# A change to a kernel

A Trainium2 kernel in raw Bass. Each change is traced through the code before it is run; then its result is given, and at the end why.

## The inputs

The reference program's inputs, by name, type and shape:

~~~text
x: float32 [8, 256, 256]
ctx_512: float32 [8, 1601, 64]
L0_xattn_Wq: float32 [2048, 256]
L0_xattn_w_kc_q: float32 [16, 128, 192]
L0_xattn_w_kc_kv: float32 [16, 128, 64]
L0_xattn_W_qr: float32 [16, 192, 64]
L0_xattn_W_kr: float32 [16, 64, 64]
L0_xattn_Wo: float32 [256, 2048]
L0_ffn_W_r: float32 [256, 1]
L0_ffn_b_r: float32 [1]
L0_ffn_W1: float32 [256, 1024]
L0_ffn_b1: float32 [1024]
L0_ffn_W2: float32 [1024, 256]
L0_ffn_b2: float32 [256]
L0_ffn_position_ids: int32 [4, 512]
L0_ffn_cache_position: int32 [512]
L1_xattn_Wq: float32 [256, 256]
L1_xattn_Wkv_expand: float32 [512, 64]
L1_xattn_Wout: float32 [256, 256]
L1_ffn_Wg: float32 [256, 8]
L1_ffn_W1: float32 [8, 256, 352]
L1_ffn_W3: float32 [8, 256, 352]
L1_ffn_W2: float32 [8, 352, 256]
L1_ffn_sw1: float32 [256, 352]
L1_ffn_sw3: float32 [256, 352]
L1_ffn_sw2: float32 [352, 256]
~~~

## The kernel

This version passes the check below. Parts that the changes do not touch are left out, as marked.

~~~python
from contextlib import ExitStack
import numpy as np
import concourse.bass as bass
from concourse import mybir
ALU = mybir.AluOpType
ACT = mybir.ActivationFunctionType
F32 = mybir.dt.float32
F16 = mybir.dt.float16
BF16 = mybir.dt.bfloat16
U32 = mybir.dt.uint32
AX = mybir.AxisListType
P = 128
BF_NP = mybir.dt.np(BF16)
B, S, D = 8, 256, 256
L = 1601
ST = S // P
NT = B * ST
DK = D // P
H0, K0, DC, DCQ, R0 = 16, 128, 64, 192, 64
LT = -(-L // P)
# ... lines 21 to 56 left out
def phase_prepare(nc, ctx, t, keep):
    def sb(name, shape, dt=F32):
        return ctx.enter_context(nc.sbuf_tensor(name, shape, dt))
    def sem(name):
        return new_semaphore(nc, name)
# ... lines 62 to 81 left out
    kv, xh, xl = keep["kv"], keep["xh"], keep["xl"]
# ... lines 83 to 128 left out
    with nc.Block() as block:
        @block.sync
        def _(sp):
# ... lines 132 to 137 left out
            def load_context(b):
# ... lines 139 to 141 left out
                sp.dma_start(kv[0:LLAST, b, LT - 1, :], t["ctx_512"][b, (LT - 1) * P:L, :]).then_inc(in_k[b], 16)
# ... lines 143 to 167 left out
            sp.dma_start(t["m_scr"].rearrange("g p c -> p g c"),
                         mzero.unsqueeze(1).broadcast_to([P, NP0, PQ])).then_inc(m_cleared, 16)
# ... lines 170 to 197 left out
        def _(pool):
            nc.gpsimd.memset(kv[:, :, LT - 1, :], 0.0).then_inc(kv_zeroed, 1)
# ... lines 200 to 202 left out
            for b in range(POOL_TURNS):
# ... lines 204 to 208 left out
                nc.gpsimd.tensor_tensor(r[:, :, h:DC], kv[:, b, :, 0:h], sink[:, :, h:DC],
# ... lines 210 to 212 left out
                nc.gpsimd.tensor_tensor(kv[:, b], kv[:, b], cosk[:], ALU.mult).then_inc(kv_turned, 1)
                pool.wait_ge(kv_turned, b + 1)
                nc.gpsimd.tensor_tensor(kv[:, b], kv[:, b], r[:], ALU.add).then_inc(roped, 1)
            pool.wait_ge(roped, POOL_TURNS)
            pool.wait_ge(amax_ready, B)
            nc.gpsimd.partition_all_reduce(aall[:], amax[:], P, bass.bass_isa.ReduceOp.max
# ... lines 219 to 300 left out
        def _(act):
            act.wait_ge(consts, 3)
            for h in range(H0):
# ... lines 304 to 308 left out
                nc.scalar.activation(w2[:, h, :], psA[h % 4][:, 0:DK * DCQ], ACT.Copy).then_inc(a_done, 1)
# ... lines 310 to 312 left out
            def x_high(g):
                n = D_XT + g
                act.wait_ge(d_full, n + 1)
                nc.scalar.activation(xh[:, :, 256 * g:256 * (g + 1)],
                                     psD[n % 4][:].rearrange("p (c s) -> p c s", c=DK), ACT.Copy
                                     ).then_inc(xh_done, 1)
            def split(h):
                for out, rows in pieces(h, 0):
                    nc.scalar.activation(out, rows, ACT.Copy, scale=w_scale[:, h:h + 1]).then_inc(w_high, 1)
# ... lines 322 to 325 left out
            for g in range(H0 // 2):
                n = A_RT + g
                act.wait_ge(a_full, n + 1)
                nc.scalar.activation(rT[:, 2 * g:2 * g + 2, :].rearrange("r h c -> r (h c)"),
                                     psA[n % 4][0:R0, :], ACT.Copy).then_inc(a_done, 1)
# ... lines 331 to 336 left out
            for g in range(N_M):
# ... lines 338 to 345 left out
                nc.scalar.activation(m[:, 2 * g:2 * g + 2, :, :].rearrange("p h e d -> p (h e d)"),
                                     psD[n % 4][0:HALF, 0:4 * DC], ACT.Copy).then_inc(m_done, 1)
            for g in range(H0 // 2):
                n = A_WOT + g
                act.wait_ge(a_full, n + 1)
                nc.scalar.activation(woT[:, 2 * g:2 * g + 2, :].rearrange("k h e -> k (h e)"),
                                     psA[n % 4][:, :], ACT.Copy).then_inc(a_done, 1)
# ... lines 353 to 356 left out
            for g in range(N_VO):
                n = D_VO + g
                act.wait_ge(d_full, n + 1)
                nc.scalar.activation(wvo[:, 2 * g:2 * g + 2, :].rearrange("p g e -> p (g e)"),
                                     psD[n % 4][:, :], ACT.Copy).then_inc(vo_done, 1)
            nc.scalar.activation(warm[:], eps[:], ACT.Exp)
        @block.vector
        def _(dve):
# ... lines 365 to 369 left out
            def top_of(b):
                dve.wait_ge(in_k[b], 32)
                nc.vector.tensor_reduce(amax[:, b:b + 1], kv[:, b], AX.XY, ALU.max,
# ... lines 373 to 384 left out
            def turn_context(b):
                half, r = DC // 2, rot[1]
                nc.vector.tensor_tensor(r[:, :, 0:half], kv[:, b, :, half:DC], sink[:, :, 0:half], ALU.mult)
                link(nc.vector.tensor_tensor(r[:, :, half:DC], kv[:, b, :, 0:half], sink[:, :, half:DC], ALU.mult))
                link(nc.vector.tensor_tensor(kv[:, b], kv[:, b], cosk[:], ALU.mult))
                link(nc.vector.tensor_tensor(kv[:, b], kv[:, b], r[:], ALU.add))
# ... lines 391 to 403 left out
            dve.sem_inc(var_ready, 1)
# ... lines 405 to 412 left out
            nc.vector.tensor_scalar(nsum[:, 0:H0], psD[0][:, 0:H0], 1e-30, None, ALU.add).then_inc(wsum_done, 1)
            dve.wait_ge(wnorm_ready, 1)
            link(nc.vector.reciprocal(w_scale[:], w_norm[:]))
            link(nc.vector.tensor_scalar(w_scale[:], w_scale[:], W_TOP, None, ALU.mult))
            dve.sem_inc(wscale_ready, 1)
# ... lines 418 to 429 left out
            link(nc.vector.tensor_scalar(bound[:], bound[:], 4.0 * D, 1e-30, ALU.mult, ALU.add))
            dve.sem_inc(b2_ready, 1)
            dve.wait_ge(aall_ready, 1)
            kscale = keep["kscale"]
            link(nc.vector.tensor_reduce(ktop[:], aall[:], AX.X, ALU.max))
            link(nc.vector.tensor_scalar(ktop[:], ktop[:], 1e-30, TURN_GROWTH / QK_TOP, ALU.add, ALU.mult))
            link(nc.vector.reciprocal(kscale[:], ktop[:]))
            link(nc.vector.tensor_copy(keep["k_unscale"][:], ktop[:]))
            dve.wait_ge(bound_ready, 1)
            link(nc.vector.reciprocal(bound[:], bound[:]))
# ... lines 440 to 442 left out
            nc.vector.tensor_tensor(
                m[:], m[:], m_scale[0:HALF, :].unsqueeze(2).unsqueeze(3).broadcast_to([HALF, H0, 2, DC]),
                ALU.mult).then_inc(m_scaled, 1)
            link(nc.vector.tensor_scalar(keep["qk_scale"][:], keep["qscale"][:], kscale[:, 0:1], None, ALU.mult))
            link(nc.vector.reciprocal(keep["qk_scale"][:], keep["qk_scale"][:]))
            for b in range(POOL_TURNS + 1, B):
                turn_context(b)
# ... lines 450 to 461 stand in the diff
        return ctx.enter_context(nc.sbuf_tensor(name, shape, dt))
    def sem(name):
        return new_semaphore(nc, name)
# ... lines 465 to 473 left out
    vb = sb("c_vb", [P, LT, 2 * DC + 1], F16)
    ident16 = keep["ident16"]
    kv, kscale = keep["kv"], keep["kscale"]
# ... lines 477 to 485 left out
    rest = [sb(f"c_rest{i}", [P, 4 * S if i < 3 else S], F16) for i in range(4)]
    exp_scale = [sb(f"c_exp_scale{i}", [P, 1]) for i in range(AHEAD)]
# ... lines 488 to 494 stand in the diff
    psV = ctx.enter_context(nc.psum_tensor("c_psV", [P, 512], F32))
    psK = [psS[i // 2][:, (i % 2) * 512:(i % 2 + 1) * 512].bitcast(F16) for i in range(4)]
    FIRST = 7
    KEYS = [(b, lo, hi) for b in range(B) for lo, hi in ((0, FIRST), (FIRST, LT))]
# ... lines 499 to 507 left out
    rest_done = sem("rest_done")
    pv_done = sem("pv_done")
# ... lines 510 to 515 stand in the diff
    in_v = [sem(f"in_v{g}") for g in range(4)]
    in_kkm = [sem(f"in_kkm{c}") for c in range(len(CHUNKS))]
    N = B * H0
# ... lines 519 to 521 left out
    def refill_x(queue, b):
        for i, part in enumerate((xh, xl)):
            queue.dma_start(xb[:, i], part[:, :, bass.ds(b * S, S)]).then_inc(in_xb, 16)
    def refill_maxima(queue, b, c):
        c0, w = CHUNKS[c]
        queue.dma_start(kkm[:, c0:c0 + w], KK1[:, bass.ds(b * L + c0, w)]).then_inc(in_kkm[c], 16)
    def refill_scores(queue, b, g):
        c0, c1 = GROUPS[g][0] * P, min(GROUPS[g][1] * P, L)
        for part, rows in ((kk1, slice(0, P)), (kk2, slice(DC, P))):
            queue.dma_start(part[rows, c0:c1], KK1[rows, bass.ds(b * L + c0, c1 - c0)]).then_inc(in_kk[g], 16)
    def refill_values(queue, b, g):
        lo, hi = GROUPS[g]
        queue.dma_start(vb[:, lo:hi, :], V[:, bass.ds(b, 1), lo:hi, :].rearrange("p o t w -> p (o t) w")
                     ).then_inc(in_v[g], 16)
    with nc.Block() as block:
        @block.sync
        def _(sp):
# ... lines 539 to 550 left out
            for p in range(2):
# ... lines 552 to 557 left out
                if p == 0:
                    for g in range(4):
                        refill_scores(sp, 0, g)
                    sp.wait_ge(v_low, 1)
                    sp.wait_ge(v_ones, B)
                    for g in range(4):
                        refill_values(sp, 0, g)
# ... lines 565 to 571 stand in the diff
                    refill_scores(sp, last, 2)
                    sp.wait_ge(s_full, 4 * n + 4)
                    refill_scores(sp, last, 3)
# ... lines 575 to 588 left out
                if last is not None and u == 3:
                    sp.wait_ge(pv_done, 4 * n + 5)
                    refill_values(sp, last, 0)
                    sp.wait_ge(pv_done, 4 * n + 6)
# ... lines 593 to 602 left out
                if last is not None and u == 2:
                    sp.wait_ge(s_full, 4 * (n + 1) + 2)
                    refill_scores(sp, last, 1)
# ... lines 606 to 617 stand in the diff
                    for u in range(AHEAD):
                        step(b * H0 + j * AHEAD + u, b * NP0 + j * (AHEAD // 2) + (AHEAD + u) // 2, u, last, x)
                with sp.Fori(0, H0 // AHEAD - 2) as j:
                    four(j)
                four(H0 // AHEAD - 2, x=following)
                four(H0 // AHEAD - 1, last=following)
# ... lines 624 to 635 stand in the diff
            sp.wait_ge(in_wR, 16 * (N // 2 + 3))
            for g in range(4):
                sp.wait_ge(in_kk[g], 32 * (B + 1))
# ... lines 639 to 642 left out
            sp.wait_ge(in_m, 16 * (N // 2 + 3))
        @block.tensor
        def _(pe):
# ... lines 646 to 653 left out
            def q_first(p, e, maxima_of=None):
                if e == 0:
                    pe.wait_ge(in_xb, 32 * (p // NP0) + 32)
                    pe.wait_ge(in_wA, 16 * (p + 1))
                    if not isinstance(p, int) or p > 0:
# ... lines 659 to 673 left out
            def maxima(n, p, k, slot):
# ... lines 675 to 677 left out
                if k == 1 and not (isinstance(n, int) and n == 0):
                    pe.wait_ge(shift_done, n)
                if not (isinstance(n, int) and n == 0 and k < ST):
# ... lines 681 to 686 left out
            def scores(n, g, slot, part=None):
# ... lines 688 to 691 left out
                for k in range(k0, k1):
                    one, i = divmod(k, hi - lo)
                    src, mov = ((kk1, q1), (kk2, q2))[one]
                    r = P if lo + i < LT - 1 else LLAST
# ... lines 696 to 699 left out
                    mm.then_inc(s_full, 1)
            def values(n, g, part=None):
# ... lines 702 to 709 stand in the diff
                for i in range(lo + t0, lo + t1):
                    r = P if i < LT - 1 else LLAST
                    for st in range(ST):
                        c0 = (i - lo) * S + st * P
                        pe.matmul(psV[:, st * W:(st + 1) * W], high[0:r, c0:c0 + P],
                                  vb[0:r, i, :],
                                  start=(i == 0 and st == 0), stop=False, skip_group_check=True)
                        mm = pe.matmul(psV[:, st * W + DC:(st + 1) * W], rest[g][0:r, c0:c0 + P],
                                       vb[0:r, i, DC:W],
                                       start=False, stop=(i == LT - 1), skip_group_check=True)
                if lo + t1 == hi:
                    mm.then_inc(pv_done, 1)
            def turn_keys(n):
                b, lo, hi = KEYS[n]
                pe.wait_ge(v_low, b + 1)
                if n >= 4:
                    pe.wait_ge(k1_done, n - 3)
                for i in range(lo, hi):
                    r = P if i < LT - 1 else LLAST
# ... lines 729 to 731 left out
            pe.sem_inc(pv_done, 4)
# ... lines 733 to 786 left out
            with pe.Fori(0, N // AHEAD) as j:
# ... lines 788 to 825 left out
        def _(act):
            def q_high(p, slot):
                act.wait_ge(qk_full, p + 1)
                for u in range(2):
                    rows = slice(u * DC, (u + 1) * DC)
                    nc.scalar.activation(q1[slot + u][rows, :], psQ[rows, S:2 * S], ACT.Copy).then_inc(qh_done, 1)
            def q_other(p, slot):
                act.wait_ge(qh_done, 4 * p + 2)
                for u in range(2):
                    rows, other = slice(u * DC, (u + 1) * DC), slice((1 - u) * DC, (2 - u) * DC)
                    nc.scalar.activation(q1[slot + u][other, :], q1[slot + u][rows, :], ACT.Copy).then_inc(qh_done, 1)
            def shift_copy(n, slot):
                act.wait_ge(shift_full, n + 1)
                for st in range(ST):
                    last = nc.scalar.activation(q2[slot][0:2 * SHIFT_ROWS, st * P:(st + 1) * P],
                                                shiftT[st * 2 * SHIFT_ROWS:(st + 1) * 2 * SHIFT_ROWS, :], ACT.Copy)
                last.then_inc(shift_done, 1)
            def exp(n, g, slot):
                lo, hi = GROUPS[g]
                r = P if hi < LT else LLAST
# ... lines 846 to 848 left out
                act.wait_ge(pv_done, 4 * n + g + 1)
                nc.scalar.activation(prob[g][0:r, 0:w], psS[g % 2][0:r, 0:w], ACT.Exp, bias=keep["ln1024"][0:r, :],
                                     scale=exp_scale[slot][0:r, :]).then_inc(exp_done, 1)
            def v_top(b):
                nc.scalar.activation(V[:, b, :, DC:2 * DC], kv[:, b], ACT.Copy, scale=kscale[:, 0:1]
                                     ).then_inc(v_high, 1)
            def keys_copy(n):
                b, lo, hi = KEYS[n]
                w = min(hi * P, L) - lo * P
                act.wait_ge(kt_full, n + 1)
# ... lines 859 to 864 stand in the diff
            keys_copy(1)
            v_top(4)
# ... lines 867 to 885 left out
            with act.Fori(0, N // AHEAD) as j:
                for u in range(AHEAD):
# ... lines 888 to 892 left out
                    exp(n, 3, u)
                    exp(n + 1, 0, (u + 1) % AHEAD)
# ... lines 895 to 900 stand in the diff
                dve.wait_ge(qA_full, p + 1)
                if not isinstance(p, int) or p > 0:
# ... lines 903 to 909 left out
            def add_first(p):
                dve.wait_ge(turnA, 3 * p + 3)
                nc.vector.tensor_tensor(roped[:, 0:2, :].rearrange("p e s -> p (e s)"), psQ[:],
                                        ropeB[:, 0:2, :].rearrange("p e s -> p (e s)"), ALU.add).then_inc(ropedA, 1)
# ... lines 914 to 922 left out
            def add_second(p):
                dve.wait_ge(turnR, 3 * p + 3)
                nc.vector.tensor_tensor(roped[:, 2, :], psQ[:, 0:S], ropeB[:, 2, :], ALU.add).then_inc(ropedR, 1)
# ... lines 926 to 931 left out
            def reduce_max(n, k):
# ... lines 933 to 937 left out
                nc.vector.tensor_reduce(mxp[:, st, c:c + 1], psM[:, st, 0:CHUNKS[c][1]], AX.X,
                                        ALU.max).then_inc(mx_done, 1)
            def scale_of(n, slot):
                nc.vector.tensor_scalar(exp_scale[slot][:], keep["qk_scale"][:, bass.ds(head(n), 1)], 1.0, None,
                                        ALU.mult).then_inc(mx_joined, 1)
            def join(n):
                dve.wait_ge(mx_done, PASSES * (n + 1))
                nc.vector.tensor_reduce(mx, mxp[:], AX.X, ALU.max).then_inc(mx_joined, 1)
                dve.wait_ge(mx_joined, 2 * n + 2)
                if not isinstance(n, int) or n > 0:
                    dve.wait_ge(shift_full, n)
                m = mx.unsqueeze(2).broadcast_to([P, ST, SHIFT_ROWS])
# ... lines 950 to 955 left out
            def v_rest(b):
                dve.wait_ge(v_high, b + 1)
# ... lines 958 to 972 stand in the diff
            dve.wait_ge(zeroed, AHEAD)
            dve.wait_ge(in_tab, 32)
# ... lines 975 to 994 left out
            reduce_max(0, 5)
            v_rest(6)
# ... lines 997 to 1003 stand in the diff
            turn_second(1)
            cos_second(1)
# ... lines 1006 to 1009 left out
            with dve.Fori(0, N // AHEAD) as j:
                for u in range(AHEAD):
# ... lines 1012 to 1024 left out
                    for k in range(2, 6):
                        reduce_max(n + 2, k)
                    if u % 2 == 0:
# ... lines 1028 to 1039 stand in the diff
        @block.gpsimd
        def _(pool):
            def rest_of(n, g):
                lo, hi = GROUPS[g]
                r, w = P if hi < LT else LLAST, (hi - lo) * S
                pool.wait_ge(exp_done, 4 * n + g + 3)
                pool.wait_ge(in_v[g], 16 * (n // H0) + 16)
# ... lines 1047 to 1065 stand in the diff
        def sb(name, shape, dt=F32):
            return ctx.enter_context(nc.sbuf_tensor(tag + name, shape, dt))
        def sem(name):
            return new_semaphore(nc, tag + name)
# ... lines 1070 to 1090 left out
    def vector(self, dve):
# ... lines 1092 to 1099 left out
        dve.sem_inc(self.var_ready, 1)
        dve.wait_ge(self.root_ready, 1)
        rstd_refined(nc, link, self.rstd[:], self.root[:], self.agg, self.tmp[:])
        dve.sem_inc(self.rstd_ready, 1)
# ... lines 1104 to 1129 left out
    def scalar_columns(self, act):
        nc = self.nc
        for g in range(NT // 2):
            act.wait_ge(self.full, g + 1)
            nc.scalar.activation(self.xT[:, :, 256 * g:256 * (g + 1)],
                                 self.banks[g % len(self.banks)][:].rearrange("p (c s) -> p c s", c=DK),
                                 ACT.Copy).then_inc(self.done, 1)
CAP = 64
# ... lines 1138 to 1143 left out
def phase_project0_ffn0(nc, ctx, t, keep, x, xn):
    def sb(name, shape, dt=F32):
        return ctx.enter_context(nc.sbuf_tensor("e_" + name, shape, dt))
    def sem(name):
        return new_semaphore(nc, "e_" + name)
    G = H0 // 2
    acc, wvo, ident = keep["acc"], keep["wvo"], keep["ident"]
# ... lines 1151 to 1178 left out
    y = sb("y", [P, SEL_T, D])
    spare = sb("spare", [P, 1])
    ps = [ctx.enter_context(nc.psum_tensor(f"e_ps{i}", [P, 512], F32)) for i in range(8)]
# ... lines 1182 to 1188 stand in the diff
    b_full, count_done, sel_ready, cum_full = sem("b_full"), sem("count_done"), sem("sel_ready"), sem("cum_full")
    pick_ready = sem("pick_ready")
    g_full, g_done, g_last, pt_full, pt_done = sem("g_full"), sem("g_done"), sem("g_last"), sem("pt_full"), sem("pt_done")
# ... lines 1192 to 1199 left out
    with nc.Block() as block:
# ... lines 1201 to 1220 left out
        def _(dve):
# ... lines 1222 to 1228 left out
            def add_rows(b):
                if b == 0:
                    dve.wait_ge(in_x, 16)
                for s in range(ST):
                    j = ST * b + s
                    dve.wait_ge(o_full, j + 1)
                    nc.vector.tensor_tensor(x[:, j, :], x[:, j, :], psO[s][:, 0:D], ALU.add).then_inc(o_done, 1)
# ... lines 1236 to 1253 left out
            def logits(b):
                dve.wait_ge(root_ready, b + 1)
                rs, tm, var = pair(rstd, b), pair(tmp, b), agg[:, ST * b:ST * b + ST, 1]
                link(nc.vector.reciprocal(rs, pair(root, b)))
                link(nc.vector.tensor_tensor(tm, rs, rs, ALU.mult))
                link(nc.vector.scalar_tensor_tensor(out=tm, in0=var, scalar=EPS, in1=tm, op0=ALU.add, op1=ALU.mult))
                link(nc.vector.tensor_scalar(tm, tm, -0.5, 1.5, ALU.mult, ALU.add))
                link(nc.vector.tensor_tensor(rs, rs, tm, ALU.mult))
                dve.wait_ge(raw_done, ST * b + ST)
                for s in range(ST):
                    j = ST * b + s
                    nc.vector.tensor_scalar(wcol[:, j:j + 1], raw[:, j:j + 1], rstd[:, j:j + 1], br[:, 0:1],
                                            ALU.mult, ALU.add).then_inc(wcol_ready, 1)
# ... lines 1267 to 1270 left out
            def select(b):
# ... lines 1272 to 1286 left out
                link(nc.vector.scalar_tensor_tensor(out=pair(base, b), in0=pair(left, b), scalar=OUT_OF_RANGE,
                                                    in1=pair(base, b), op0=ALU.mult, op1=ALU.add))
            def choose(b):
                dve.wait_ge(cum_full, b + 1)
                link(nc.vector.tensor_tensor(pair(slot, b), pair(psC, b), pair(base, b), ALU.add))
                nc.vector.tensor_tensor(pick[:, ST * b:ST * b + ST, :],
                                        pair(slot, b).unsqueeze(2).broadcast_to([P, ST, P]),
                                        iota[:].unsqueeze(1).broadcast_to([P, ST, P]),
                                        ALU.is_equal).then_inc(pick_ready, 1)
            nc.vector.memset(eps[:], EPS).then_inc(eps_made, 1)
# ... lines 1297 to 1303 stand in the diff
                    scale_batch(dve, nc.vector, b + 1)
                add_rows(b)
# ... lines 1306 to 1316 left out
            for j in range(NT):
                nc.vector.scalar_tensor_tensor(out=x[:, j, :], in0=xn[:, j, :], scalar=left[:, j:j + 1],
                                               in1=x[:, j, :], op0=ALU.mult, op1=ALU.add).then_inc(kept, 1)
            dve.wait_ge(kept, NT)
            dve.wait_ge(in_w, 64)
            for k in range(SEL_T + 1):
                if k < SEL_T:
                    dve.wait_ge(y_full, k + 1)
                    nc.vector.tensor_tensor(y[:, k, :], ps[k][:, 0:D], b2[:], ALU.add).then_inc(y_done, 1)
                for j in range(max(k - 1, 0) * TPS, k * TPS):
                    dve.wait_ge(b2_full, j + 1)
                    nc.vector.scalar_tensor_tensor(out=x[:, j, :], in0=ps[4 + j % 4][:, 0:D],
                                                   scalar=gate[:, j:j + 1], in1=x[:, j, :],
                                                   op0=ALU.mult, op1=ALU.add).then_inc(b2_done, 1)
        @block.tensor
        def _(pe):
            def turn(b):
                for s in range(ST):
                    pe.wait_ge(cs_ready, ST * b + s + 1)
                    for half in range(2):
                        if b > 0:
                            pe.wait_ge(t_done, 4 * (b - 1) + 2 * s + half + 1)
                        for g in range(4):
                            h = 2 * (4 * half + g)
                            mm = pe.transpose(psT[2 * s + half][:, g * P:(g + 1) * P],
                                              acc[b % 2][:, s, h:h + 2, :].rearrange("p h d -> p (h d)"), ident)
# ... lines 1343 to 1350 left out
            def spread(b):
# ... lines 1352 to 1354 left out
                for s in range(ST):
                    j = ST * b + s
                    mm = pe.transpose(psB[:, (b % 2) * S + s * P:(b % 2) * S + (s + 1) * P],
                                      wcol[:, j:j + 1].broadcast_to([P, P]), ident)
# ... lines 1359 to 1389 left out
            for b in range(B):
                turn(b)
                project(b, 0)
                if b == 1:
                    pe.wait_ge(ones_made, 2)
# ... lines 1395 to 1435 left out
        def _(act):
            def columns(b, s):
                for half in range(2):
# ... lines 1439 to 1441 left out
                    nc.scalar.activation(cT[s][:, 4 * half:4 * half + 4, :].rearrange("p g c -> p (g c)"),
                                         psT[2 * s + half][:], ACT.Copy, scale=keep["k_unscale"][:, 0:1]
# ... lines 1444 to 1448 left out
            act.wait_ge(eps_made, 2)
# ... lines 1450 to 1456 left out
            for k in range(SEL_T - 1):
                act.wait_ge(g_full, k + 1)
                nc.scalar.activation(xgT[:, :, k * P:(k + 1) * P],
                                     ps[k][:, 0:DK * P].rearrange("p (c s) -> p c s", c=DK),
                                     ACT.Copy).then_inc(g_done, 1)
            for g in range(NT // 4):
                act.wait_ge(pt_full, g + 1)
                nc.scalar.activation(pickT[:, 4 * g:4 * g + 4, :].rearrange("p j c -> p (j c)"), ps[4 + g][:],
                                     ACT.Copy).then_inc(pt_done, 1)
# ... lines 1466 to 1472 left out
NH = P // HD
# ... lines 1474 to 1476 left out
def phase_qkv1(nc, ctx, t, x, xn, xT, qT, kT, v, vm):
    def sb(name, shape, dt=F32):
        return ctx.enter_context(nc.sbuf_tensor("f_" + name, shape, dt))
    def sem(name):
        return new_semaphore(nc, "f_" + name)
# ... lines 1482 to 1495 left out
    with nc.Block() as block:
# ... lines 1497 to 1558 left out
        def _(act):
            norm.scalar_root(act)
            act.wait_ge(a_full, 1)
            nc.scalar.activation(wkvT[:], psA[0][0:DC, :], ACT.Copy).then_inc(a_done, 1)
            for g in range(NQ):
                act.wait_ge(a_full, 2 + g)
                nc.scalar.activation(cT[:, g * 512:(g + 1) * 512], psA[(1 + g) % 3][0:DC, :],
                                     ACT.Copy).then_inc(a_done, 1)
            act.wait_ge(a_full, 2 + NQ)
            nc.scalar.activation(wqT[:].rearrange("p c e -> p (c e)"), psA[(1 + NQ) % 3][:],
                                 ACT.Copy).then_inc(a_done, 1)
            for e in range(DK):
                for g in range(NQ):
                    n = 2 + NQ + e * NQ + g
                    act.wait_ge(a_full, n + 1)
                    nc.scalar.activation(kT[:, e, g * 512:(g + 1) * 512], psA[n % 3][:],
                                         ACT.Copy).then_inc(a_done, 1)
# ... lines 1576 to 1589 left out
def phase_attention1(nc, ctx, t, x, qT, kT, v, vm):
    def sb(name, shape, dt=F32):
        return ctx.enter_context(nc.sbuf_tensor("g_" + name, shape, dt))
    def sem(name):
        return new_semaphore(nc, "g_" + name)
# ... lines 1595 to 1606 left out
    rec = sb("rec", [P, ST * NH])
# ... lines 1608 to 1622 left out
    pv_done = sem("pv_done")
# ... lines 1624 to 1638 left out
    with nc.Block() as block:
        @block.sync
        def _(sp):
# ... lines 1642 to 1646 left out
            def queries(b, u):
                sp.dma_start(q[u][:], qT[:, :, bass.ds(b * S, S)]).then_inc(in_q[u], 16)
# ... lines 1649 to 1657 left out
        def _(pool):
# ... lines 1659 to 1672 left out
            with pool.Fori(0, B // 2) as j:
                for u in range(2):
# ... lines 1675 to 1677 left out
                    pool.wait_ge(pv_done, UNITS * b + 2)
                    values(nxt(b), 1 - u)
        @block.tensor
        def _(pe):
# ... lines 1682 to 1705 left out
            def values(b, k, u):
# ... lines 1707 to 1724 left out
                mm.then_inc(pv_done, 1)
# ... lines 1726 to 1747 left out
            pe.sem_inc(t_full, 1)
            pe.sem_inc(pv_done, 2)
# ... lines 1750 to 1777 left out
        def _(act):
# ... lines 1779 to 1790 left out
            def copy_r(b, hh):
# ... lines 1792 to 1794 left out
                nc.scalar.activation(rT[:], psX[:, 0:S], ACT.Copy).then_inc(r_copied, 1)
            act.sem_inc(exp_done, 1)
            act.sem_inc(r_copied, 1)
# ... lines 1798 to 1815 left out
        def _(dve):
            def maxima(b, k):
# ... lines 1818 to 1822 left out
                nc.vector.tensor_reduce(bias[k % 2][:, 0:nh], psS[k % 2][:].rearrange("p (h k) -> p h k", h=nh),
                                        AX.X, ALU.max, negate=True).then_inc(bias_ready, 1)
            def drain_t(b, k):
                n = UNITS * b + k
                dve.wait_ge(t_full, n + 2)
                dve.wait_ge(pv_done, n + 1)
                nc.vector.tensor_copy(pT[k % 2][:], psT[:]).then_inc(pt_done, 1)
            def reciprocals(b, hh):
                n = HH * b + hh
                dve.wait_ge(exp_done, UNITS * b + 3 * hh + 4)
                nc.vector.reciprocal(rec[:], sums[:, hh, :]).then_inc(r_chain, 1)
                dve.wait_ge(r_chain, n + 1)
                nc.vector.tensor_copy(recx[:].rearrange("p s h w -> p (s h) w"),
                                      rec[:].unsqueeze(2).broadcast_to([P, ST * NH, HD])).then_inc(r_ready, 1)
            def normalise(b, hh):
                n = HH * b + hh
                dve.wait_ge(r_copied, n + 2)
                dve.wait_ge(pv_done, UNITS * b + 3 * hh + 5)
                nc.vector.tensor_tensor(oT[hh][:], psO[:, 0:S], rT[:], ALU.mult).then_inc(o_done, 1)
            def add(b):
                dve.wait_ge(p_full, b + 1)
                rows = x[:, bass.ds(b * ST, ST), :]
                nc.vector.tensor_tensor(rows, rows, psX[:].rearrange("p (s d) -> p s d", s=ST),
                                        ALU.add).then_inc(p_done, 1)
            dve.wait_ge(wo_full, 1)
            nc.vector.tensor_copy(woT[:].rearrange("p c e -> p (c e)"), psX[:]).then_inc(wo_done, 1)
            dve.sem_inc(pt_done, 1)
            dve.sem_inc(o_done, 1)
            dve.sem_inc(p_done, 1)
# ... lines 1852 to 1880 left out
def phase_moe(nc, ctx, t, x, rows, xT):
    def sb(name, shape, dt=F32):
        return ctx.enter_context(nc.sbuf_tensor("m_" + name, shape, dt))
    def sem(name):
        return new_semaphore(nc, "m_" + name)
# ... lines 1886 to 1937 left out
    sent = [sem(f"m_sent{i}") for i in range(2)]
# ... lines 1939 to 1949 left out
    with nc.Block() as block:
        @block.sync
        def _(sp):
# ... lines 1953 to 1983 left out
            for u in range(2):
                sp.wait_ge(sent[u], 32 * (E1 // 2))
# ... lines 1986 to 1998 left out
        def _(pool):
# ... lines 2000 to 2009 left out
            for j in range(NT):
                nc.gpsimd.indirect_dma_start(
                    out=t["xd_scr"], out_offset=bass.IndirectOffsetOnAxis(ap=s_idx[:, j:j + 1], axis=0),
                    in_=rows[:, j, :], in_offset=None, bounds_check=E1 * CAP1 - 1, oob_is_err=False
                ).then_inc(scattered, 16)
            for e in range(E1):
                for r in range(2):
                    pool.wait_ge(y_done, 2 * (HEAD + e) + r + 3)
                    nc.gpsimd.indirect_dma_start(
                        out=t["routed_scr"],
                        out_offset=bass.IndirectOffsetOnAxis(ap=xd[:].bitcast(U32)[:, e, r, D:D + 1], axis=0),
                        in_=yo[e % 2][:, r, :], in_offset=None, bounds_check=B * S - 1, oob_is_err=False
                    ).then_inc(sent[e % 2], 16)
        @block.tensor
        def _(pe):
# ... lines 2025 to 2052 left out
            def shared(n, i, last):
                moving = (lambda c: xT[:, c, i * CAP1:(i + 1) * CAP1] if isinstance(i, int) else
                          xT[:, c, bass.ds(i * CAP1, CAP1)])
# ... lines 2056 to 2078 left out
            for j in range(NT - 1):
                left = NT - 1 - j
                mm = pe.matmul(psR[:, (j + 1) * E1:w], onesb[:],
                               ohb[:, j:j + 1, :].broadcast_to([P, left, E1]),
# ... lines 2083 to 2097 left out
        def _(act):
# ... lines 2099 to 2105 left out
            def own(e, u):
                act.wait_ge(xt_full, e + 1)
                nc.scalar.activation(xt[u][:].rearrange("p c s -> p (c s)"), psH[3][:],
                                     ACT.Copy).then_inc(xt_done, 1)
# ... lines 2110 to 2117 left out
            act.sem_inc(xt_done, 1)
# ... lines 2119 to 2124 left out
        def _(dve):
# ... lines 2126 to 2136 left out
            def add_shared(n, i):
                for r in range(2):
                    dve.wait_ge(y_full, 2 * n + r + 1)
                    row = x[:, bass.ds(2 * i + r, 1), :].rearrange("p o d -> p (o d)")
                    nc.vector.tensor_tensor(row, row, psY[r][:, 0:D], ALU.add).then_inc(y_done, 1)
            def weigh(e):
                for r in range(2):
                    if r == 0 and e >= 2:
                        dve.wait_ge(sent[e % 2], 32 * (e // 2))
# ... lines 2146 to 2150 left out
            dve.sem_inc(g_done, FTN)
            dve.sem_inc(y_done, 2)
# ... lines 2153 to 2157 left out
            link(nc.vector.tensor_reduce(top[:], logit[:], AX.X, ALU.max))
            nc.vector.tensor_tensor(ex[:], logit[:], top[:].unsqueeze(2).broadcast_to([P, NT, E1]),
                                    ALU.subtract).then_inc(l_done, 1)
            dve.wait_ge(ex_ready, 1)
            link(nc.vector.tensor_reduce(tot[:], ex[:], AX.X, ALU.add))
            link(nc.vector.tensor_reduce(top[:], ex[:], AX.X, ALU.max))
            link(nc.vector.tensor_tensor(val[:], ex[:], top[:].unsqueeze(2).broadcast_to([P, NT, E1]), ALU.is_ge))
            link(nc.vector.tensor_tensor(val[:], val[:], rank[:].unsqueeze(1).broadcast_to([P, NT, E1]), ALU.mult))
            link(nc.vector.tensor_reduce(pos[:], val[:], AX.X, ALU.max))
            link(nc.vector.tensor_tensor(oh[:], val[:], pos[:].unsqueeze(2).broadcast_to([P, NT, E1]),
                                         ALU.is_equal))
            nc.vector.tensor_copy(ohb[:], oh[:]).then_inc(oh_ready, 1)
            link(nc.vector.reciprocal(tot[:], tot[:]))
            nc.vector.tensor_tensor(row_gates, tot[:].unsqueeze(2), top[:].unsqueeze(2),
                                    ALU.mult).then_inc(gates_ready, 1)
            link(nc.vector.tensor_tensor(val[:], oh[:], ebase[:].unsqueeze(1).broadcast_to([P, NT, E1]), ALU.mult))
            link(nc.vector.tensor_reduce(ebs[:], val[:], AX.X, ALU.add))
# ... lines 2175 to 2181 left out
            link(nc.vector.tensor_reduce(pos[:], cum[:], AX.X, ALU.add))
            link(nc.vector.tensor_scalar(keepm[:], pos[:], CAP1 + 0.5, None, ALU.is_lt))
            link(nc.vector.scalar_tensor_tensor(out=slot[:], in0=pos[:], scalar=-1.0, in1=ebs[:],
                                                op0=ALU.add, op1=ALU.add))
            link(nc.vector.tensor_tensor(slot[:], slot[:], keepm[:], ALU.mult))
            link(nc.vector.tensor_scalar(keepm[:], keepm[:], -OUT_OF_RANGE, OUT_OF_RANGE, ALU.mult, ALU.add))
            link(nc.vector.tensor_tensor(slot[:], slot[:], keepm[:], ALU.add))
# ... lines 2189 to 2208 left out
            for k in range(4):
# ... lines 2210 to 2214 left out
                nc.vector.tensor_tensor(x[:, rows_k, :], x[:, rows_k, :], back[:, rows_k, :],
                                        ALU.add).then_inc(x_final, 1)
# ... lines 2217 to 2223 stand in the diff
def tables():
    def rope(length, dim):
# ... lines 2226 to 2241 left out
    for name, tab in (("cosk", cos_k), ("sink", sgn)):
        full = np.zeros((LT * P, DC), np.float32)
        full[:L] = tab
        tabs[name] = full.reshape(LT, P, DC).transpose(1, 0, 2)
    tabs["ident"] = np.eye(P, dtype=np.float32)
    tabs["upper"] = np.triu(np.ones((P, P), np.float32)).astype(BF_NP)
    tabs["iota"] = np.broadcast_to(np.arange(P, dtype=np.float32), (P, P))
    first = np.repeat(np.arange(B, dtype=np.float32) % 2 * CAP - 1.0, ST)
    tabs["cap_base"] = np.broadcast_to(first, (P, NT))
# ... lines 2251 to 2253 left out
    tabs["rank"] = np.broadcast_to(np.arange(E1, 0, -1, dtype=np.float32), (P, E1))
    tabs["token"] = np.arange(B * S, dtype=np.uint32).reshape(NT, P).T
    tabs["ebase"] = np.broadcast_to(np.arange(E1, dtype=np.float32) * CAP1, (P, E1))
    tabs["ident16"] = np.eye(P, dtype=np.float16)
    return {k: np.ascontiguousarray(v) for k, v in tabs.items()}
def build(nc, t):
    LIVE.clear()
    with ExitStack() as whole:
        def sb(ctx, name, shape, dt=F32):
            return ctx.enter_context(nc.sbuf_tensor(name, shape, dt))
        k_unscale = sb(whole, "k_unscale", [P, 1])
        kv = sb(whole, "kv", [P, B * LT * DC])[:]
        n_acc = ST * H0 * DC
        acc = [kv[:, i * n_acc:(i + 1) * n_acc].rearrange("p (s h d) -> p s h d", s=ST, h=H0) for i in range(2)]
# ... lines 2268 to 2275 stand in the diff
            "qk_scale": sb(layer0, "qk_scale", [P, H0]),
            "k_unscale": k_unscale,
            "acc": acc,
            "wvo": wvo,
            "ident": ident,
            "rec": rec,
# ... lines 2282 to 2290 left out
            "kv": kv.rearrange("p (b t d) -> p b t d", b=B, t=LT),
# ... lines 2292 to 2302 left out
        keep["V"] = sb(layer0, "V", [P, B, LT, 2 * DC + 1], F16)
# ... lines 2304 to 2314 left out
        with ExitStack() as layer1:
            qT = sb(layer1, "qT", [P, DK, B * S])
            kT = sb(layer1, "kT", [P, DK, B * S])
            v = kv[:, 0:NT * D].rearrange("p (j d) -> p j d", j=NT)
# ... lines 2319 to 2346 left out
~~~

## The check

Each version is built for the chip and then run in the instruction-level simulator with its race detector on. The run must end, and the outputs must be finite and agree with the reference within bounds. A version can fail by a data race, a semaphore race, a deadlock, NaN or inf, wrong values, a read of memory that it has not written, or a refusal by the build. The simulator fills memory that was never written with NaN and refuses most reads of bytes that still belong to an earlier tile.

## Change 1, to the kernel above

~~~diff
--- before.py
+++ after.py
@@ -450,12 +450,12 @@
 def load_heads(queue, t, keep, b):
     for s in range(ST):
         queue.dma_start(keep["acc"][b % 2][:, s],
-                        t["acc_scr"][b * H0:(b + 1) * H0, :, s, :].rearrange("h p d -> p h d")
+                        t["acc_scr"][b * H0 + 1:(b + 1) * H0 + 1, :, s, :].rearrange("h p d -> p h d")
                         ).then_inc(keep["in_acc"][b % 2], 16)
 def scale_heads(compute, keep, b, s):
     rows = keep["acc"][b % 2][:, s]
     compute.tensor_tensor(rows, rows,
-                          keep["rec"][:, b * H0:(b + 1) * H0, s:s + 1].broadcast_to([P, H0, DC]),
+                          keep["rec"][:, b * H0 + 1:(b + 1) * H0 + 1, s:s + 1].broadcast_to([P, H0, DC]),
                           ALU.mult).then_inc(keep["cs_ready"], 1)
 def phase_attention0(nc, ctx, t, keep):
     def sb(name, shape, dt=F32):
@@ -488,7 +488,7 @@
     mxp = sb("c_mxp", [P, ST, len(CHUNKS)])
     mcol = sb("c_mcol", [P, ST, 2 * SHIFT_ROWS], F16)
     W = 2 * DC + 1
-    acc = [sb(f"c_acc{i}", [P, ST, DC]) for i in range(2)]
+    acc = [sb(f"c_acc{i}", [P, ST, W]) for i in range(2)]
     psS = [ctx.enter_context(nc.psum_tensor(f"c_psS{i}", [P, 1024], F32)) for i in range(2)]
     psM = ctx.enter_context(nc.psum_tensor("c_psM", [P, 2, 512], F32))
     psQ = ctx.enter_context(nc.psum_tensor("c_psQ", [P, 512], F32))
@@ -510,6 +510,7 @@
     pv_drained = sem("pv_drained")
     sent = [sem(f"sent{i}") for i in range(2)]
     zeroed, filled = sem("c_zeroed"), sem("kk2_filled")
+    acc_zeroed, summed, inverted = sem("acc_zeroed"), sem("summed"), sem("inverted")
     v_ones, v_high, v_low = sem("v_ones"), sem("v_high"), sem("v_low")
     kt_full, k1_done = sem("kt_full"), sem("k1_done")
     in_kk = [sem(f"in_kk{g}") for g in range(4)]
@@ -565,7 +566,6 @@
             sp.wait_ge(v_low, B)
             sp.wait_ge(k1_done, 2 * B)
             sp.sem_inc(sent[0], 16)
-            sp.sem_inc(sent[1], 16)
             def step(n, p, u, last=None, x=None):
                 if last is not None and u == 3:
                     sp.wait_ge(s_full, 4 * n + 3)
@@ -606,12 +606,13 @@
                 if last is not None and u == 3:
                     sp.wait_ge(pv_done, 4 * n + 7)
                     refill_values(sp, last, 2)
-                sp.wait_ge(pv_drained, 2 * n + 2)
-                sp.dma_start(t["acc_scr"][n], acc[u % 2][:]).then_inc(sent[u % 2], 16)
+                sp.wait_ge(summed, 2 * n + 2)
+                sp.dma_start(t["acc_scr"][n], acc[(u + 1) % 2][:, :, DC:2 * DC]).then_inc(sent[(u + 1) % 2], 16)
                 if last is not None and u == 1:
                     sp.wait_ge(mx_full, PASSES * (n + 2) + 8)
                     refill_maxima(sp, last, 3)
                 if last is not None and u == 3:
+                    sp.wait_ge(pv_done, 4 * n + 8)
                     refill_values(sp, last, 3)
             def batch_steps(b, following):
                 def four(j, last=None, x=None):
@@ -624,12 +625,14 @@
             with sp.Fori(0, B - 1) as b:
                 batch_steps(b, b + 1)
             for u in range(2):
-                sp.wait_ge(sent[u], 16 + 16 * (H0 // 2))
+                sp.wait_ge(sent[u], 16 + 16 * H0)
             sp.dma_start(keep["wvo"], keep["wvo_made"][:]).then_inc(keep["in_wvo"], 16)
             for i in range(2):
                 load_heads(sp, t, keep, i)
             sp.dma_start(keep["ident"], t["ident"]).then_inc(keep["in_ident"], 16)
             batch_steps(B - 1, 0)
+            sp.wait_ge(summed, 2 * N + 2)
+            sp.dma_start(t["acc_scr"][N], acc[1][:, :, DC:2 * DC]).then_inc(sent[1], 16)
             for u in range(2):
                 sp.wait_ge(sent[u], 16 + 16 * (N // 2))
             sp.wait_ge(in_wA, 16 * (N // 2 + 3))
@@ -702,8 +705,7 @@
                 lo, hi = GROUPS[g]
                 t0, t1 = part or (0, hi - lo)
                 if g == 0:
-                    if not isinstance(n, int) or n > 0:
-                        pe.wait_ge(pv_drained, 2 * n)
+                    pe.wait_ge(pv_drained, n + 1)
                 if t0 == 0:
                     pe.wait_ge(rest_done, 4 * n + g + 1)
                 high = prob[g][:].bitcast(BF16).rearrange("p (c t) -> p c t", t=2)[:, :, 1]
@@ -859,6 +861,7 @@
                 nc.scalar.activation(KK1[:, b * L + lo * P:b * L + lo * P + w], psK[n % 4][:, 0:w],
                                      ACT.Copy).then_inc(k1_done, 1)
             act.sem_inc(exp_done, 2)
+            act.sem_inc(pv_drained, 1)
             for b in range(4):
                 v_top(b)
             keys_copy(0)
@@ -895,6 +898,10 @@
                     if u % 2 == 1:
                         q_high((AHEAD // 2) * j + (AHEAD + u) // 2, u - 1)
                     exp(n + 1, 1, (u + 1) % AHEAD)
+                    act.wait_ge(pv_done, 4 * n + 8)
+                    act.wait_ge(sent[u % 2], 16 * (2 * j + u // 2) + 16)
+                    nc.scalar.activation(acc[u % 2][:].rearrange("p s w -> p (s w)"), psV[:, 0:ST * W],
+                                         ACT.Copy).then_inc(pv_drained, 1)
         @block.vector
         def _(dve):
             def turn_first(p):
@@ -958,15 +965,6 @@
                 nc.vector.scalar_tensor_tensor(out=V[:, b, :, 0:DC], in0=kv[:, b], scalar=kscale[:, 0:1],
                                                in1=V[:, b, :, DC:2 * DC], op0=ALU.mult,
                                                op1=ALU.subtract).then_inc(v_low, 1)
-            def drain(n, u, j):
-                dve.wait_ge(pv_done, 4 * n + 8)
-                dve.wait_ge(sent[u % 2], 16 * (2 * j + u // 2) + 16)
-                both = psV[:, 0:ST * W].rearrange("p (s w) -> p s w", s=ST)
-                nc.vector.tensor_reduce(acc[u % 2][:],
-                                        both[:, :, 0:2 * DC].rearrange("p s (t d) -> p s d t", t=2),
-                                        AX.X, ALU.add).then_inc(pv_drained, 1)
-                nc.vector.reciprocal(keep["rec"][:, bass.ds(n, 1), :].rearrange("p o s -> p (o s)"),
-                                     both[:, :, 2 * DC]).then_inc(pv_drained, 1)
             for slot in range(AHEAD):
                 nc.vector.memset(q2[slot][2 * SHIFT_ROWS:DC, :], 0.0).then_inc(zeroed, 1)
             v_rest(0)
@@ -997,7 +995,6 @@
             reduce_max(0, 6)
             reduce_max(0, 7)
             v_rest(7)
-            dve.wait_ge(v_low, B)
             scale_of(0, 0)
             join(0)
             scale_of(1, 1)
@@ -1028,12 +1025,13 @@
                         add_first(p)
                     else:
                         q_low(p, u - 1)
-                        drain(n, u, j)
                     reduce_max(n + 2, 6)
-                    if u % 2 == 0:
-                        drain(n, u, j)
                     scale_of(n + 2, (u + 2) % AHEAD)
                     reduce_max(n + 2, 7)
+            dve.wait_ge(summed, 2 * H0 + 2)
+            first = keep["rec"][:, 1:H0 + 1, :]
+            nc.vector.reciprocal(first, first).then_inc(inverted, 1)
+            dve.wait_ge(inverted, 1)
             dve.wait_ge(keep["in_acc"][0], 32)
             for s in range(ST):
                 scale_heads(nc.vector, keep, 0, s)
@@ -1047,19 +1045,30 @@
                 high = prob[g][:].bitcast(BF16).rearrange("p (c t) -> p c t", t=2)[:, :, 1]
                 nc.gpsimd.tensor_tensor(rest[g][0:r, 0:w], prob[g][0:r, 0:w], high[0:r, 0:w],
                                         ALU.subtract).then_inc(rest_done, 1)
+            def total(n, i):
+                pool.wait_ge(pv_drained, n + 1)
+                nc.gpsimd.tensor_tensor(acc[i][:, :, DC:2 * DC], acc[i][:, :, DC:2 * DC], acc[i][:, :, 0:DC],
+                                        ALU.add).then_inc(summed, 1)
+                nc.gpsimd.tensor_copy(keep["rec"][:, bass.ds(n, 1), :].rearrange("p o s -> p (o s)"),
+                                      acc[i][:, :, 2 * DC]).then_inc(summed, 1)
             nc.gpsimd.memset(kk2[0:2 * SHIFT_ROWS, :], SHIFT_ONE).then_inc(filled, 1)
             nc.gpsimd.memset(kk2[2 * SHIFT_ROWS:DC, :], 0.0).then_inc(filled, 1)
             pool.wait_ge(filled, 2)
             for b in range(B):
                 nc.gpsimd.memset(V[:, b, :, 2 * DC:2 * DC + 1], 1.0).then_inc(v_ones, 1)
+            nc.gpsimd.memset(acc[1][:], 0.0).then_inc(acc_zeroed, 1)
             rest_of(0, 0)
+            pool.wait_ge(acc_zeroed, 1)
+            pool.wait_ge(v_low, B)
             with pool.Fori(0, N // AHEAD) as j:
                 for u in range(AHEAD):
                     n = AHEAD * j + u
                     rest_of(n, 1)
                     rest_of(n, 2)
                     rest_of(n, 3)
+                    total(n, (u + 1) % 2)
                     rest_of(n + 1, 0)
+            total(N, 1)
 class Norm:
     POOL_TILES = 3
     def __init__(self, nc, ctx, t, x, xn, xT, tag, banks):
@@ -1182,7 +1191,7 @@
     psT, psO, psB, psC = ps[0:4], ps[4:6], ps[6], ps[7]
     in_acc, cs_ready = keep["in_acc"], keep["cs_ready"]
     in_c, in_x, in_w = sem("in_c"), sem("in_x"), sem("in_w")
-    ones_made, eps_made = sem("ones_made"), sem("eps_made")
+    ones_made, eps_made, inverted = sem("ones_made"), sem("eps_made"), sem("inverted")
     t_full, t_done, o_full, o_done = sem("t_full"), sem("t_done"), sem("o_full"), sem("o_done")
     stats_done, agg_done, raw_done, root_ready = sem("stats_done"), sem("agg_done"), sem("raw_done"), sem("root_ready")
     chain, wcol_ready, rows_done = sem("chain"), sem("wcol_ready"), sem("rows_done")
@@ -1297,7 +1306,10 @@
             nc.vector.memset(onesb[:], 1.0).then_inc(ones_made, 1)
             nc.vector.memset(onesf[:], 1.0).then_inc(ones_made, 1)
             nc.vector.memset(spare[:], 0.0).then_inc(eps_made, 1)
+            later = keep["rec"][:, H0 + 1:B * H0 + 1, :]
+            nc.vector.reciprocal(later, later).then_inc(inverted, 1)
             dve.wait_ge(ones_made, 2)
+            dve.wait_ge(inverted, 1)
             dve.wait_ge(in_c, 80)
             for b in range(B):
                 if b + 1 < B:
@@ -2217,7 +2229,7 @@
 SCRATCH = {
     "w2_scr": (NP0, P, DK * PQ),
     "m_scr": (NP0, P, PQ),
-    "acc_scr": (B * H0, P, ST, DC),
+    "acc_scr": (B * H0 + 1, P, ST, DC),
     "xd_scr": (E1 * CAP1, RW),
     "routed_scr": (B * S, D),
 }
@@ -2268,8 +2280,8 @@
         n_wvo = H0 // 2 * D
         wvo = kv[:, 2 * n_acc:2 * n_acc + n_wvo].rearrange("p (g d) -> p g d", g=H0 // 2)
         ident = kv[:, 2 * n_acc + n_wvo:2 * n_acc + n_wvo + P]
-        first = B * LT * DC - B * H0 * ST
-        rec = kv[:, first:first + B * H0 * ST].rearrange("p (n s) -> p n s", s=ST)
+        n_rec = (B * H0 + 1) * ST
+        rec = kv[:, B * LT * DC - n_rec:B * LT * DC].rearrange("p (n s) -> p n s", s=ST)
         layer0 = whole.enter_context(ExitStack())
         keep = {
             "qscale": sb(layer0, "qscale", [P, H0]),
~~~

### Trace

1. Hunks in order.
- `load_heads`, `scale_heads`: row index of `acc_scr` and `rec` moves by +1.
- SBUF `c_acc{i}`: last dim DC=64 becomes W=129.
- New semaphores `acc_zeroed`, `summed`, `inverted`.
- sync: the `sem_inc(sent[1],16)` goes; `step` waits on `summed`, sends columns DC:2DC of `acc[(u+1)%2]`, adds a `pv_done` wait before refill 3; the middle wait becomes 16+16*H0; a tail DMA sends row N.
- tensor: `values` waits `pv_drained >= n+1`.
- scalar: a `pv_drained` seed of 1, and a copy of `psV` into `acc[u%2]`.
- vector: `drain` and one `v_low` wait go; a reciprocal of `rec[1:17]` comes.
- gpsimd: `total`, a memset of `acc[1]`, and waits `acc_zeroed`, `v_low`.
- next phase: reciprocal of `rec[17:129]`, own `inverted`.
- `acc_scr` has 129 rows; `rec` has 129*2 columns at the end of `kv`.

2. Does the +1 index match its producers? `total(n, (u+1)%2)` waits `pv_drained >= n+1`: the seed plus copies of heads 0..n-1. For n=0 it works on zeroed `acc[1]`, giving row 0 zeros. For n=1 it takes `acc[0]`, head 0, into row 1. For n=64 (u=0) it takes `acc[1]`, head 63. `total(N, 1)` takes head 127, u=3, from `acc[1]`, into row 128. Row n holds head n-1, so batch b reads rows 16b+1..16b+16. Batch 7 ends at 128, inside 129 rows.

3. Is the arithmetic the old one? The removed reduce added columns 0:64 and 64:128 of each of two blocks. The new add puts 0:64 onto 64:128 in fp32 and sends 64:128; column 128 goes to `rec` and is inverted later. The matmuls write `st*W:(st+1)*W` for both st, so all 258 copied columns are written, in one 512-column bank. ScalarE may read PSUM; gpsimd touches only SBUF `acc` and `rec`, as the Trainium skill's PSUM page requires.

4. Can ScalarE overwrite `acc[u%2]` early? Its wait is `sent[u%2] >= 16*(2j+u//2)+16`.
- n=0: sent[0]>=16, the seed.
- n=1: sent[1]>=16, the DMA of sync step 0.
- n=2: sent[0]>=32, step 1, which sent head 0.
- n=3: sent[1]>=32, step 2, which sent head 1.
- n=127: j=31, sent[1]>=16*63+16=1024, 64 DMAs at even steps 0..126.
Each DMA follows `summed >= 2n+2`, so both gpsimd instructions have read or written that buffer. Two DMAs on one `sent` are never in flight together: step 2 needs `summed` 6, hence copy 1, hence sent[1]>=16. The counts close.

5. gpsimd neighbours: the add writes columns 64:128 and the copy reads column 128, so they are disjoint. The memset of `acc[1]` is waited for with `acc_zeroed`. The Trainium skill's GPSIMD page warns about reading partitions that another core wrote in the preceding Pool instruction; here every partition maps to itself, and the real dependence has a wait.

6. PSUM reuse: `values(n,0)` waits `pv_drained >= n+1`, n copies plus the seed. For n=0 the seed passes. The copy waits `pv_done >= 4n+8`, where the seed is 4 and head n's four groups give 4(n+1). No collision on `psV` remains.

7. Does ScalarE now block in a cycle? It waits for group 3 of head n after `exp(n+1,1)`, and its next-step work lies behind. The PE loop (788-825) is left out. The old code bounds it: for even u, DVE waited for that same `pv_done` before `reduce_max(n+2,7)`; for odd u even before pass 6. Hence PE reaches `values(n,3)` without `join(n+2)`, so without the shift and scores of head n+2. `scores(n+1,3)` needs psS[1] free, from `exp(n+1,1)`, already issued. `rest_of(n,3)` precedes `total(n)` on gpsimd. The remaining suspect is `sent`: copy n needs sync step n-1, which needs `total(n-1)`, which needs copy n-2. That chain descends. The omitted waits in sync step n-1 cannot be read, though its printed ones concern PE progress already made by then.

8. What went with DVE's drain waits? `scale_of(n+2)` rewrites the slot of head n-2, read by its exps. `reduce_max(n+2,6)` needs a matmul of head n+2. That matmul's place in the unseen PE loop is inferred to be step n, beyond `values(n-1,3)`, which needed `rest_done` of head n-1 and so the exps of n-2. `q_low` stood before the odd drain already. The order appears kept.

9. The removed sync wait implied `pv_done` 4n+8; refill 3 now has that wait explicitly. Refills 0, 1, 2 have 4n+5, 4n+6, 4n+7 printed or in context.

10. `rec` over `kv`: 8*13*64=6656 columns; `rec` starts at 6656-258=6398. `ident` ends at 4096+2048+128=6272. No overlap. First write is `total(0)`, after `pool.wait_ge(v_low, B)`. Each `v_low` follows `v_high`, so ScalarE and DVE reads of `kv` are finished. `turn_keys` waits on `v_low`; its operand line is left out, and `rest_of(0,3)` needs scores that PE should issue after it. Can that new wait hang? `v_rest(7)` follows `reduce_max(0,7)`, which needs no `rest_of(0,1)` in the printed code. Removing DVE's own `v_low` wait leaves no DVE writer of `rec` until the loop ends.

11. Inversion: `summed >= 34` means `total(16)` is complete, rows 1..16 ready. gpsimd may still write later rows, which are disjoint. `inverted` is waited for before `scale_heads`. Next phase: rows 17..128 are inverted after the block ends, and batches 1..7 scale on DVE after `inverted`. Row 0, zero, is never inverted, so no inf arises.

12. Scratch reads: batches 0 and 1 need rows 1..32. sent[0]: 16 plus odd rows 1..31, 16*16, is 272. sent[1]: even rows 0..32, 17*16, is 272. The wait 16+16*16=272 fits exactly. At the end: sent[0]=16+64*16=1040; sent[1]=65*16=1040; the wait is 16+1024=1040, reachable, and it covers row 128.

13. Space: two buffers grow by 130*4=520 bytes each, 1040 in all. The SBUF total cannot be formed. The semaphore count and the naming helper are left out.

14. Weighed: no printed line fails. The riskiest new access is ScalarE's write of `acc[u%2]` against the DMA and gpsimd; `act.wait_ge(sent[u % 2], ...)` with the sync wait on `summed` closes it. Residual doubt lies in the omitted PE order and in space. The change is expected to pass.

Verdict before the run: it passes the check (chance of passing: 84 in 100).

### Result

The version passed the check. It also gave the right result on a Trainium2 chip.

## Why change 1 passed

A near version failed with a data race:

~~~text
RaceCondition: Single-core race (core 0)
WRITE(c_vb) without proper synchronization with prior op READ(c_vb) which is PE instruction #1931, but this WRITE is only synchronized with PE instructions through #1927. The current op is SDMA packets on HWDGE queue of SP (qSPDynamicHW) engines 0,1,2,3,4,5,6,7,8,9,10,11,12,13,14,15 (#128 on engine 0).
Prior Instruction I-2433 :  PE Matmult out=[dt.float32@c_psV_set+129:[[512, 128], [1, 129]]] in=[dt.float16@c_vb_set+1548:[[1677, 65], [1, 129]], dt.bfloat16@c_prob3_set+257:[[512, 65], [2, 128]]] start_tensor_calc=False stop_tensor_calc=False tile_size=(128, 128) tile_position=(0, 0) 
[cut]
~~~

From that version to this one:

~~~diff
--- before.py
+++ after.py
@@ -613,4 +613,5 @@
                     refill_maxima(sp, last, 3)
                 if last is not None and u == 3:
+                    sp.wait_ge(pv_done, 4 * n + 8)
                     refill_values(sp, last, 3)
             def batch_steps(b, following):
~~~

The riskiest place is the removed wait's second job. `pv_drained >= 2n+2` meant that `drain(n)` had run, hence `pv_done >= 4n+8`. Its successor, `sp.wait_ge(summed, 2 * n + 2)`, needs `total(n)`, hence `pv_drained >= n+1`. That reaches only the copy of head n-1, hence `pv_done >= 4n+4`. At `u == 3` the earlier refills raise this to 4n+7, which is group 2 of head n. Group 3 is still uncovered.

`sp.wait_ge(pv_done, 4 * n + 8)` covers it: the seed of 4 plus four increments for each of heads 0..n is exactly 4n+8. The near version differs only by lacking this line. Its message names the pair. A write of `c_vb` on `qSPDynamicHW` meets a read at `c_vb_set+1548` over 65 partitions. 1548 is 12*129, so this is tile 12 with LLAST = 1601-1536 = 65 rows, beside `c_prob3`: a matmul of `values(n, 3)`. The writer is thus `refill_values(sp, last, 3)`, ordered only through #1927 and not through #1931.

The deciding rule, a refill only after the last reader's increment, comes from the code's counts and the message. The Trainium skill's DMA page adds that DMA engines do not wait on semaphores; the issuing sequencer must.

The trace in hindsight. The forecast was right. Step 9 decided it: the removed wait implied 4n+8, and refill 3 now waits for it explicitly. It did not spell out that `summed` alone gives only 4n+4. Step 7 rested on the left-out PE loop, step 8 on an inferred matmul place, and step 10 on a left-out operand line and PE order. The pass settles for the simulator that no hang or race follows from these. It also settles the doubts about space and semaphore count in step 13. The chip run gave the right result.

To carry over. When a wait in a DMA queue is replaced by one on a stage that lags a head behind, recompute what the new count implies for every later refill on that queue, and check that each still follows the last read of its buffer.
